# A change to a kernel

A Trainium2 kernel in Tile for eight cores. Each change is traced through the code before it is run; then its result is given, and at the end why.

## The inputs

From the reference program:

~~~python
kernel_name = 'mk_prb_d1_jaxref_r8_455eb1'
~~~

The reference program's inputs, by name, type and shape, before any split over the cores:

~~~text
L0_attn_hidden_states: bfloat16 [1, 1024, 512]
L0_attn_in_proj_w: bfloat16 [18560, 512]
L0_attn_conv_w: bfloat16 [10240, 1, 4]
L0_attn_conv_b: bfloat16 [10240]
L0_attn_dt_bias: bfloat16 [128]
L0_attn_A_log: bfloat16 [128]
L0_attn_D: bfloat16 [128]
L0_attn_norm_w: bfloat16 [8192]
L0_attn_out_proj_w: bfloat16 [512, 8192]
L0_ffn_c1_w: bfloat16 [16, 512]
L0_ffn_c2_w: bfloat16 [1792, 16]
L0_ffn_w1: bfloat16 [1792, 512]
L0_ffn_w2t: bfloat16 [1792, 512]
~~~

## The kernel

This version passes the check below.

~~~python
import concourse.bass as bass
import concourse.tile as tile
from concourse import mybir
from concourse.kernels.custom_comms.mesh import (
    tile_mesh_allgather_device,
    tile_mesh_reducescatter_device,
)
ALL8 = ("core_a", "core_b", "hbm")
BF = mybir.dt.bfloat16
F32 = mybir.dt.float32
ACT = mybir.ActivationFunctionType
ALU = mybir.AluOpType
AX = mybir.AxisListType
P = 128
HID = 512
T = 1024
NC_ = T // P
KK = HID // P
H = 16
HD = 64
DIN = 8192
GRP = 1024
INT = 224
PIECES = (2, 2, 2, 2)
LOOK = 2
GLOOK = 2
def input_shard_spec():
    return {
        "L0_attn_dt_bias": (ALL8,),
        "L0_attn_A_log": (ALL8,),
        "L0_attn_D": (ALL8,),
        "L0_attn_norm_w": (ALL8,),
        "L0_attn_out_proj_w": (None, ALL8),
        "L0_ffn_c2_w": (ALL8, None),
        "L0_ffn_w1": (ALL8, None),
        "L0_ffn_w2t": (ALL8, None),
    }
def kernel(tc, ins, outs):
    nc = tc.nc
    x_d = ins["L0_attn_hidden_states"]
    w_d = ins["L0_attn_in_proj_w"]
    cw_d = ins["L0_attn_conv_w"]
    cb_d = ins["L0_attn_conv_b"]
    out = outs[0]
    pid = nc.sync.partition_id()
    with (
        tc.sbuf_pool(name="const", bufs=1) as cst,
        tc.sbuf_pool(name="raw", bufs=1) as rawp,
        tc.sbuf_pool(name="work", bufs=2) as wk,
        tc.psum_pool(name="ps", bufs=2) as ps,
    ):
        def psA(shape, name, dt=F32):
            return ps.tile(shape, dt, name=name, tag="A", bufs=3)
        def psY(shape, name):
            return ps.tile(shape, F32, name=name, tag="Y", bufs=3)
        def psT(shape, name, dt=BF):
            return ps.tile(shape, dt, name=name, tag="T", bufs=2)
        def r2(shape, name):
            return rawp.tile(shape, BF, name=name, tag="r2", bufs=8)
        ET = mybir.EngineType
        with tc.manual_schedule(engines={ET.SP, ET.Activation}):
            nc.scalar.preload_act_table_set("natural_log_exp_and_others")
            xin = []
            def load_x(g, eng):
                t_ = wk.tile([P, 2, HID], BF, name="xin", tag="xin", bufs=4)
                eng.dma_start(out=t_[:], in_=x_d[0, g * 2 * P:(g + 1) * 2 * P, :].rearrange("(c p) k -> p c k", p=P))
                xin.append(t_)
            load_x(0, nc.scalar)
            load_x(1, nc.scalar)
            wdc = rawp.tile([32, HID], BF, name="wdc")
            wb = r2([P, 2, HID], "wb")
            wxT = cst.tile([P, KK, GRP], BF, name="wxT")
            for k in range(KK):
                nc.sync.dma_start_transpose(out=wxT[:, k, :], in_=w_d[bass.ds(pid * GRP + DIN, GRP), k * P:(k + 1) * P])
            load_x(2, nc.sync)
            load_x(3, nc.sync)
            for i in range(2):
                nc.sync.dma_start(out=wb[:, i, :], in_=w_d[bass.ds(pid * P + (2 * DIN + 1024 * i), P), :])
            nc.sync.dma_start(out=wdc[0:16, :], in_=w_d[bass.ds(pid * H + (2 * DIN + 2048), H), :])
            nc.sync.dma_start(out=wdc[16:32, :], in_=ins["L0_ffn_c1_w"][:, :])
            cwx = cst.tile([P, 8, 4], BF, name="cwx")
            cwb = cst.tile([P, 2, 4], BF, name="cwb")
            cbb = cst.tile([P, 2], BF, name="cbb")
            cbx = cst.tile([P, 8], BF, name="cbx")
            wgT = cst.tile([P, KK, GRP], BF, name="wgT")
            wbT = cst.tile([P, KK, 2, P], BF, name="wbT")
            nc.sync.dma_start(
                out=cwx[:],
                in_=cw_d[bass.ds(pid * GRP, GRP), 0, :].rearrange("(p q) k -> p q k", q=8),
            )
            nc.sync.dma_start(out=cbx[:], in_=cb_d[bass.ds(pid * GRP, GRP)].rearrange("(p q) -> p q", q=8))
            for i in range(2):
                nc.sync.dma_start(out=cwb[:, i, :], in_=cw_d[bass.ds(pid * P + (DIN + 1024 * i), P), 0, :])
                nc.sync.dma_start(out=cbb[:, i:i + 1], in_=cb_d[bass.ds(pid * P + (DIN + 1024 * i), P)].unsqueeze(1))
            for i in range(2):
                nc.sync.dma_start_transpose(out=wbT[:, :, i, :], in_=wb[:, i, :])
            c2 = rawp.tile([112, 2, 2, 16], BF, name="c2")
            for i in range(2):
                nc.sync.dma_start(out=c2[:, :, i, :], in_=ins["L0_ffn_c2_w"].rearrange("(q p) k -> p q k", q=2))
            for k in range(KK):
                nc.sync.dma_start_transpose(out=wgT[:, k, :], in_=w_d[bass.ds(pid * GRP, GRP), k * P:(k + 1) * P])
            w1T = cst.tile([P, KK, INT], BF, name="w1T")
            for k in range(KK):
                nc.sync.dma_start_transpose(out=w1T[:, k, :], in_=ins["L0_ffn_w1"][:, k * P:(k + 1) * P])
            w2 = cst.tile([112, 2, HID], BF, name="w2")
            nc.sync.dma_start(out=w2[:], in_=ins["L0_ffn_w2t"].rearrange("(q p) k -> p q k", q=2))
            wo = [r2([P, GRP], "wo") for _ in range(4)]
            for mb in range(4):
                nc.sync.dma_start(out=wo[mb][:], in_=ins["L0_attn_out_proj_w"][mb * P:(mb + 1) * P, :])
            xres = cst.tile([P, NC_, HID // 8], BF, name="xres")
            nc.sync.dma_start(out=xres[:], in_=x_d[0, :, bass.ds(pid * (HID // 8), HID // 8)].rearrange("(c p) k -> p c k", p=P))
            nw = cst.tile([P, 8], BF, name="nw")
            nc.sync.dma_start(out=nw[:], in_=ins["L0_attn_norm_w"].rearrange("(p q) -> p q", q=8))
        with tc.manual_schedule(engines={ET.Pool, ET.DVE}):
            onesf = cst.tile([P, P], F32, name="onesf")
            nc.vector.memset(onesf[:], 1.0)
            onesb = cst.tile([P, P], BF, name="onesb")
            nc.vector.memset(onesb[:], 1.0)
            def tri(name, cmp, base, pat, mult, src, dt_):
                f = cst.tile([P, P], dt_, name=name)
                nc.gpsimd.affine_select(out=f[:], in_=src[:], compare_op=cmp, fill=0.0,
                                        base=base, pattern=[[pat, P]], channel_multiplier=mult)
                return f
            ident = tri("identb", ALU.is_equal, 0, -1, 1, onesb, BF)
            alog = cst.tile([P, H], BF, name="alog")
            dtb = cst.tile([P, H], BF, name="dtb")
            dD = cst.tile([P, H], BF, name="dD")
            for t_, nm in ((dtb, "L0_attn_dt_bias"), (alog, "L0_attn_A_log"), (dD, "L0_attn_D")):
                nc.gpsimd.dma_start(out=t_[:], in_=ins[nm][:].unsqueeze(0).broadcast_to([P, H]))
            le_f = tri("lef", ALU.is_ge, 0, 1, -1, onesf, F32)
            le_b = tri("leb", ALU.is_ge, 0, 1, -1, onesb, BF)
            gt_f = tri("gtf", ALU.is_gt, 0, -1, 1, onesf, F32)
            gt_b = tri("gtb", ALU.is_gt, 0, -1, 1, onesb, BF)
            mhalf = cst.tile([P, 2], F32, name="mhalf")
            nc.gpsimd.memset(mhalf[:, 0:1], -0.5)
            nc.gpsimd.memset(mhalf[:, 1:2], 0.5)
            eps = cst.tile([P, 1], F32, name="eps")
            nc.vector.memset(eps[:], 1e-5)
            leE = cst.tile([P, P, H], BF, name="leE")
            nc.gpsimd.tensor_copy(out=leE[:], in_=le_b[:].unsqueeze(2).broadcast_to([P, P, H]))
        def cp(eng, out, in_):
            if eng is nc.scalar:
                nc.scalar.copy(out=out, in_=in_)
            else:
                eng.tensor_copy(out=out, in_=in_)
        def transpose_group(srcs, dst, width=P, eng=None, rows=P):
            n = len(srcs)
            pt = psT([P, n, width], "ptr")
            for i, s in enumerate(srcs):
                nc.tensor.transpose(pt[0:rows, i, :], s, ident[0:s.shape[0], 0:s.shape[0]])
            cp(eng or nc.vector, dst, pt[0:rows])
        xnT = cst.tile([P, KK, T], BF, name="xnT")
        mvs = cst.tile([P, 2, 4, 2], F32, name="mvs")
        rss = cst.tile([P, 2, 4], F32, name="rss")
        def ln_stats(c):
            st = wk.tile([P, 6], F32, name="st")
            nc.vector.bn_stats(out=st[:], in_=xin[c // 2][:, c % 2, :])
            nc.vector.bn_aggr(out=mvs[:, c // 4, c % 4, :], in_=st[:])
        def ln_rstd(c, n=2):
            r = rss[:, c // 4, c % 4:c % 4 + n]
            nc.scalar.activation(out=r, in_=mvs[:, c // 4, c % 4:c % 4 + n, 1], func=ACT.Ln, bias=eps[:])
            nc.scalar.activation(out=r, in_=r, func=ACT.Exp, scale=-0.5)
        def ln_apply(c):
            xn = xin[c // 2][:, c % 2, :]
            nc.vector.tensor_scalar(out=xn, in0=xn, scalar1=mvs[:, c // 4, c % 4, 0:1],
                                    scalar2=rss[:, c // 4, c % 4:c % 4 + 1], op0=ALU.subtract, op1=ALU.mult)
        def ln_trans(c, eng=nc.scalar):
            xn = xin[c // 2][:, c % 2, :]
            transpose_group([xn[:, k * P:(k + 1) * P] for k in range(KK)],
                            xnT[:, :, c * P:(c + 1) * P], eng=eng)
        wdcT = cst.tile([P, KK, 32], BF, name="wdcT")
        PAD = 3
        bpre = cst.tile([P, 2, PAD + T], BF, name="bpre")
        nc.vector.memset(bpre[:, :, 0:PAD], 0.0)
        xpre = cst.tile([P, 2, 8 * (PAD + 512)], BF, name="xpre")
        def xp(q, th, a=0, b=PAD + 512):
            return xpre[:, th, q * (PAD + 512) + a:q * (PAD + 512) + b]
        nc.vector.memset(xpre[:, 0, :].rearrange("p (q t) -> p q t", q=8)[:, :, 0:PAD], 0.0)
        cwxf = cst.tile([P, 8, 4], F32, name="cwxf")
        cwbf = cst.tile([P, 2, 4], F32, name="cwbf")
        cbxf = cst.tile([P, 8], F32, name="cbxf")
        dgb = cst.tile([P, 2, 4, P], BF, name="dgb")
        BCT = cst.tile([P, 2, T], BF, name="BCT")
        Btok = cst.tile([P, NC_, P], BF, name="Btok")
        nc.vector.memset(dgb[:, 0], 0.0)
        def warm(n):
            wt = psY([P, 512], "warm")
            for _ in range(n):
                nc.tensor.matmul(wt[:], onesb[:], dgb[:, 0].rearrange("p k f -> p (k f)"), start=True, stop=True)
        def proj1(dst, lhs, th, eng):
            pp = psA([P, 512], "pp")
            for k in range(KK):
                nc.tensor.matmul(pp[:], lhs(k), xnT[:, k, th * 512:(th + 1) * 512],
                                 start=(k == 0), stop=(k == KK - 1))
            cp(eng, dst, pp[:])
        def proj_bc(i, th, eng):
            t0 = th * 512
            proj1(bpre[:, i, PAD + t0:PAD + t0 + 512], lambda k: wbT[:, k, i, :], th, eng)
        def proj_x(q, th, eng):
            proj1(xp(q, th, PAD), lambda k: wxT[:, k, :].rearrange("p (c q) -> p q c", q=8)[:, q, :], th, eng)
        z = cst.tile([P, NC_, H], F32, name="z")
        za = cst.tile([P, NC_, H], F32, name="za")
        dt = cst.tile([P, NC_, H], F32, name="dt")
        Ab = cst.tile([P, H], F32, name="Ab")
        a = cst.tile([P, NC_, H], F32, name="a")
        abf = cst.tile([P, NC_, H], BF, name="abf")
        edec = cst.tile([P, 3, NC_, H], F32, name="edec")
        uhl = cst.tile([P, NC_, 2, 16], BF, name="uhl")
        dtx = cst.tile([P, NC_, H, 8], BF, name="dtx")
        ex = cst.tile([P, NC_, H, 8], BF, name="ex")
        wx_ = cst.tile([P, NC_, H, 8], BF, name="wx_")
        sx = cst.tile([P, NC_, H, 8], BF, name="sx")
        dDx = cst.tile([P, H, 8], BF, name="dDx")
        zps = []
        def dt_proj():
            zp = psA([P, NC_, 32], "zp")
            zps.append(zp)
            for c in range(NC_):
                for k in range(KK):
                    nc.tensor.matmul(zp[:, c, :], xnT[:, k, c * P:(c + 1) * P], wdcT[:, k, :],
                                     start=(k == 0), stop=(k == KK - 1))
        def dt_chain1():
            zp = zps[0]
            nc.vector.tensor_tensor(out=z[:], in0=zp[:, :, 0:16], in1=dtb[:].unsqueeze(1).broadcast_to([P, NC_, H]),
                                    op=ALU.add)
            nc.vector.scalar_tensor_tensor(out=za[:], in0=z[:], scalar=-1.0, in1=z[:], op0=ALU.mult, op1=ALU.min)
            nc.scalar.activation(out=Ab[:], in_=alog[:], func=ACT.Exp)
            nc.scalar.activation(out=za[:], in_=za[:], func=ACT.Exp)
            nc.scalar.activation(out=za[:], in_=za[:], func=ACT.Ln, bias=1.0)
            nc.vector.tensor_copy(out=uhl[:, :, 0, :], in_=zp[:, :, 16:32])
            nc.vector.tensor_tensor(out=uhl[:, :, 1, :], in0=zp[:, :, 16:32], in1=uhl[:, :, 0, :], op=ALU.subtract)
        def dt_chain2():
            nc.vector.scalar_tensor_tensor(out=dt[:], in0=z[:], scalar=0.0, in1=za[:], op0=ALU.max, op1=ALU.add)
            nc.vector.scalar_tensor_tensor(out=a[:], in0=dt[:], scalar=-1.0,
                                           in1=Ab[:].unsqueeze(1).broadcast_to([P, NC_, H]),
                                           op0=ALU.mult, op1=ALU.mult)
            nc.vector.tensor_copy(out=abf[:], in_=a[:])
        def decays():
            cums = psA([P, 3, NC_ * H], "cums")
            af = a[:].rearrange("p c h -> p (c h)")
            nc.tensor.matmul(cums[:, 0, :], le_f[:], af, start=True, stop=True)
            nc.tensor.matmul(cums[:, 1, :], gt_f[:], af, start=True, stop=True)
            nc.tensor.matmul(cums[:, 2, :], onesf[:], af, start=True, stop=True)
            nc.scalar.activation(out=edec[:].rearrange("p s c h -> p s (c h)"), in_=cums[:], func=ACT.Exp)
        def expand():
            nc.vector.tensor_tensor(out=edec[:, 1], in0=edec[:, 1], in1=dt[:], op=ALU.mult)
            for t_, src in ((dtx, dt[:]), (ex, edec[:, 0]), (wx_, edec[:, 1]), (sx, edec[:, 2])):
                nc.gpsimd.tensor_copy(out=t_[:], in_=src.unsqueeze(3).broadcast_to([P, NC_, H, 8]))
            nc.gpsimd.tensor_copy(out=dDx[:], in_=dD[:].unsqueeze(2).broadcast_to([P, H, 8]))
        L = cst.tile([P, NC_, H, P], BF, name="L")
        Rs = {}
        def makeR(c, eng=nc.vector):
            R = wk.tile([P, P, H], BF, name="R", tag="r4", bufs=3)
            eng.tensor_tensor(out=R[:], in0=leE[:], in1=abf[:, c, :].unsqueeze(1).broadcast_to([P, P, H]),
                                    op=ALU.mult)
            Rs[c] = R
        def makeL(c, b):
            df = psY([P, 32, H], "df")
            nc.tensor.matmul(df[:].rearrange("p i h -> p (i h)"), gt_b[:],
                             Rs[c][:, b * 32:(b + 1) * 32, :].rearrange("p i h -> p (i h)"), start=True, stop=True)
            nc.scalar.activation(out=L[:, c, :, b * 32:(b + 1) * 32].rearrange("p h i -> p i h"),
                                 in_=df[:], func=ACT.Exp)
        def conv_consts(i):
            for t_, src in (((cwxf, cwx), (cbxf, cbx)), ((cwbf, cwb),))[i]:
                nc.vector.tensor_copy(out=t_[:], in_=src[:])
        def conv_diag_bc():
            for i in range(2):
                nc.gpsimd.tensor_tensor(out=dgb[:, i], in0=ident[:].unsqueeze(1).broadcast_to([P, 4, P]),
                                        in1=cwbf[:, i, :].unsqueeze(2).broadcast_to([P, 4, P]), op=ALU.mult)
        bcs = {}
        def conv_bc_pe(th, psum):
            t0 = th * 512
            for i in range(2):
                pp = psum([P, 512], "pp")
                for k in range(4):
                    nc.tensor.matmul(pp[:], dgb[:, i, k, :], bpre[:, i, t0 + k:t0 + k + 512],
                                     start=(k == 0), stop=(k == 3))
                bcs[th, i] = pp
        def conv_bc_act(th):
            t0 = th * 512
            for i in range(2):
                nc.scalar.activation(out=BCT[:, i, t0:t0 + 512], in_=bcs[th, i][:], func=ACT.Silu, bias=cbb[:, i:i + 1])
        def b_trans(th):
            nc.sync.dma_start_transpose(out=Btok[:, th * 4:(th + 1) * 4, :], in_=BCT[:, 0, th * 512:(th + 1) * 512])
        def conv_x(q, th, eng=nc.vector):
            if th == 0:
                nc.gpsimd.tensor_copy(out=xp(q, 1, 0, PAD), in_=xp(q, 0, 512))
            ta = wk.tile([P, 2, 512], BF, name="ta", tag="xin", bufs=4)
            tb = wk.tile([P, 2, 512], BF, name="tb", tag="xin", bufs=4)
            for k in range(4):
                one = dict(scalar2=cbxf[:, q:q + 1], op1=ALU.add) if k == 0 else dict(scalar2=None)
                eng.tensor_scalar(out=(ta if k < 2 else tb)[:, k % 2, :], in0=xp(q, th, k, k + 512),
                                  scalar1=cwxf[:, q, k:k + 1], op0=ALU.mult, **one)
            eng.tensor_tensor(out=ta[:], in0=ta[:], in1=tb[:], op=ALU.add)
            nc.gpsimd.tensor_tensor(out=xp(q, th, PAD), in0=ta[:, 0, :], in1=ta[:, 1, :], op=ALU.add)
        xtall = cst.tile([P, NC_, 8, P], BF, name="xtall")
        xts = [xtall[:, c].rearrange("p q (h d) -> p q h d", h=H) for c in range(NC_)]
        xcs = [wxT[:].rearrange("p c (q d) -> p c q d", q=8),
               xpre[:, 0, 0:4 * GRP].rearrange("p (c q d) -> p c q d", c=4, q=8)]
        dgx = {}
        NQ = 4
        def silu_x(q, th, src):
            nc.scalar.activation(out=xcs[th][:, :, q, :], in_=src, func=ACT.Silu, bias=cbx[:, q:q + 1])
        def conv_silu(c, th, nq=8):
            src = xpre[:, th, :].rearrange("p (q t) -> p q t", q=8)[:, 0:nq, PAD + c * P:PAD + (c + 1) * P]
            nc.scalar.activation(out=xcs[th][:, c, 0:nq, :], in_=src, func=ACT.Silu)
        def conv_diag(q):
            if q % 2 == 0:
                dgx[q // 2] = wk.tile([P, 2, 4, P], BF, name="dgx", tag="xin", bufs=4)
            nc.gpsimd.tensor_tensor(out=dgx[q // 2][:, q % 2], in0=ident[:].unsqueeze(1).broadcast_to([P, 4, P]),
                                    in1=cwxf[:, q, :].unsqueeze(2).broadcast_to([P, 4, P]), op=ALU.mult)
        def conv_pe(q, th):
            pp = psA([P, 4, P], "pp")
            for k in range(4):
                nc.tensor.matmul(pp[:].rearrange("p c d -> p (c d)"), dgx[q // 2][:, q % 2, k, :],
                                 xp(q, th, k, k + 512), start=(k == 0), stop=(k == 3))
            silu_x(q, th, pp[:])
        def x_trans(th, cs=range(4)):
            for c in cs:
                nc.sync.dma_start_transpose(out=xtall[:, th * 4 + c], in_=xcs[th][:, c].rearrange("p q d -> p (q d)"))
        uT = cst.tile([32, NC_, P], BF, name="uT")
        c2T = cst.tile([32, 2, 112], BF, name="c2T")
        woT = cst.tile([P, 8, HID], BF, name="woT")
        nwf = cst.tile([P, 8], F32, name="nwf")
        def ffn_weights():
            transpose_group([c2[:, q].rearrange("p i k -> p (i k)") for q in range(2)], c2T[:], width=112, rows=32)
            transpose_group([uhl[:, c].rearrange("p i k -> p (i k)") for c in range(NC_)], uT[:], rows=32,
                            eng=nc.scalar)
        def out_weights(qs):
            if 0 in qs:
                nc.vector.tensor_copy(out=nwf[:], in_=nw[:])
            for q in qs:
                pt = psT([P, 4, P], "ptr")
                for mb in range(4):
                    nc.tensor.transpose(pt[:, mb, :], wo[mb][:].rearrange("p (c q) -> p q c", q=8)[:, q, :], ident[:])
                nc.vector.tensor_scalar(out=woT[:, q, :], in0=pt[:].rearrange("p a b -> p (a b)"),
                                        scalar1=nwf[:, q:q + 1], scalar2=None, op0=ALU.mult)
        def bch(t_, n=8):
            return t_.unsqueeze(1).broadcast_to([P, n, H, 8])
        Ds = {c: {} for c in range(NC_)}
        piece_of = [(p, j, n) for p, n in enumerate(PIECES) for j in range(n)]
        state = {"part": None}
        def rms(c):
            D = Ds[c]
            ms = wk.tile([P, 1], F32, name="ms")
            rr = wk.tile([P, 2], F32, name="rr")
            nc.gpsimd.tensor_scalar(out=ms[:], in0=D["ssq"][:], scalar1=1.0 / GRP, scalar2=1e-5,
                                    op0=ALU.mult, op1=ALU.add)
            nc.gpsimd.tensor_tensor(out=rr[:], in0=ms[:].broadcast_to([P, 2]), in1=mhalf[:], op=ALU.pow)
            D["rr"] = rr
        def state_decay(c):
            if 0 < c < NC_ - 1:
                Sd = wk.tile([P, 8, H, 8], BF, name="Sd", bufs=1)
                nc.gpsimd.tensor_tensor(out=Sd[:], in0=Ds[c]["S"][:], in1=bch(sx[:, c]), op=ALU.mult)
                Ds[c]["Sd"] = Sd
        def cross(c):
            if c == 0:
                return
            t1 = wk.tile([P, 8, H, 8], BF, name="t1")
            for hf in range(2):
                cs = psY([P, 4, H, 8], "cs")
                qs = slice(hf * 4, (hf + 1) * 4)
                nc.tensor.matmul(cs[:].rearrange("p q h d -> p (q h d)"), BCT[:, 1, c * P:(c + 1) * P],
                                 Ds[c]["S"][:, qs].rearrange("p q h d -> p (q h d)"),
                                 start=True, stop=True)
                nc.vector.tensor_tensor(out=t1[:, qs], in0=cs[:], in1=bch(ex[:, c], 4), op=ALU.mult)
            Ds[c]["u"] = t1
        def cross_add(c):
            if c > 0:
                t1 = Ds[c]["u"]
                nc.vector.tensor_tensor(out=t1[:], in0=t1[:], in1=Ds[c]["Dx"], op=ALU.add)
        def ffn_scale(c):
            D = Ds[c]
            hs = wk.tile([P, INT], BF, name="hs")
            nc.vector.tensor_scalar(out=hs[:], in0=D["hm"][:], scalar1=D["rr"][:, 1:2], scalar2=None, op0=ALU.mult)
            D["hs"] = hs
        def new_state(c):
            if c == NC_ - 1:
                return
            D = Ds[c]
            Snew = wk.tile([P, 8, H, 8], BF, name="Sst")
            for hf in range(2):
                dS = psY([P, 512], "dS")
                qs = slice(hf * 4, (hf + 1) * 4)
                nc.tensor.matmul(dS[:], Btok[:, c, :], D["xw"][:, qs].rearrange("p q h d -> p (q h d)"),
                                 start=True, stop=True)
                nc.scalar.copy(out=Snew[:, qs].rearrange("p q h d -> p (q h d)"), in_=dS[:])
            Ds[c + 1]["S"] = Snew
        def state_add(c):
            if 0 < c < NC_ - 1:
                Snew = Ds[c + 1]["S"]
                nc.vector.tensor_tensor(out=Snew[:], in0=Snew[:], in1=Ds[c]["Sd"][:], op=ALU.add)
        def ydiag(c, hf):
            D = Ds[c]
            if hf == 0:
                D["y"] = wk.tile([P, 8, H, 8], BF, name="y")
            y = D["y"]
            Yd = psY([P, 8, 8, 8], "Yd")
            for h in range(8):
                nc.tensor.matmul(Yd[:, h], L[:, c, hf * 8 + h, :], D["xs"][:, :, hf * 8 + h, :],
                                 start=True, stop=True)
            hs = slice(hf * 8, (hf + 1) * 8)
            nc.scalar.copy(out=y[:, :, hs, :].rearrange("p q h d -> p h q d"), in_=Yd[:])
        def ygate(c):
            D = Ds[c]
            y = D["y"]
            nc.vector.tensor_tensor(out=y[:], in0=y[:], in1=(D["u"][:] if c > 0 else D["Dx"]), op=ALU.add)
            nc.vector.tensor_tensor(out=y[:], in0=y[:], in1=D["sg"][:], op=ALU.mult)
        def ysquare(c):
            D = Ds[c]
            sq = wk.tile([P, GRP], BF, name="sq", bufs=1)
            D["ssq"] = wk.tile([P, 1], F32, name="ssq")
            nc.scalar.activation(out=sq[:], in_=D["y"][:].rearrange("p q h d -> p (q h d)"), func=ACT.Square,
                                 accum_out=D["ssq"][:])
        def ytrans(c):
            D = Ds[c]
            yf = D["y"][:].rearrange("p q h d -> p (q h d)")
            D["yT"] = wk.tile([P, 8, P], BF, name="yT")
            transpose_group([yf[:, q * P:(q + 1) * P] for q in range(8)], D["yT"][:], eng=nc.scalar)
        def htrans(c):
            D = Ds[c]
            D["hT"] = wk.tile([112, 2, P], BF, name="hT")
            transpose_group([D["hs"][:, q * 112:(q + 1) * 112] for q in range(2)], D["hT"][:], rows=112, eng=nc.scalar)
        def outproj(c, steps=range(10)):
            D = Ds[c]
            for q in steps:
                if q == 0:
                    D["p1"] = psA([P, HID], "p1")
                if q < 8:
                    nc.tensor.matmul(D["p1"][:], D["yT"][:, q, :], woT[:, q, :], start=(q == 0),
                                     stop=(q == 7 and c >= NC_ - 2))
                else:
                    nc.tensor.matmul(D["p1"][:], D["hT"][:, q - 8, :], w2[:, q - 8, :], start=False, stop=(q == 9))
        def ffn_trans(c, eng):
            D = Ds[c]
            D["hT"] = wk.tile([112, 2, P], BF, name="hT")
            transpose_group([D["hm"][:, q * 112:(q + 1) * 112] for q in range(2)], D["hT"][:], rows=112, eng=eng)
        def ffn_out(c, evac=True):
            D = Ds[c]
            p2 = psA([P, HID], "p2")
            for q in range(2):
                nc.tensor.matmul(p2[:], D["hT"][:, q, :], w2[:, q, :], start=(q == 0), stop=(q == 1))
            D["p2"] = p2
            if evac:
                ffn_evac(c)
        def ffn_evac(c):
            D = Ds[c]
            D["F"] = wk.tile([P, HID], F32, name="F", tag="xin", bufs=4)
            nc.scalar.copy(out=D["F"][:], in_=D["p2"][:])
        def part_sum(c):
            D = Ds.pop(c)
            pc, j, n = piece_of[c]
            if j == 0:
                state["part"] = wk.tile([P, n, HID], BF, name="part")
            part = state["part"]
            nc.vector.scalar_tensor_tensor(out=part[:, j, :], in0=D["p1"][:], scalar=D["rr"][:, 0:1], in1=D["F"][:],
                                           op0=ALU.mult, op1=ALU.add)
            return (c - j, n, part) if j == n - 1 else None
        def ytrans2(c):
            D = Ds[c]
            yf = D["y"][:].rearrange("p q h d -> p (q h d)")
            D["yT"] = wk.tile([P, 8, P], BF, name="yT")
            for i, e in ((0, nc.scalar), (1, nc.vector)):
                transpose_group([yf[:, q * P:(q + 1) * P] for q in range(4 * i, 4 * i + 4)],
                                D["yT"][:, 4 * i:4 * i + 4, :], eng=e)
        def part_out(c):
            D = Ds.pop(c)
            p1 = D["p1"]
            pc, j, n = piece_of[c]
            if j == 0:
                state["part"] = wk.tile([P, n, HID], BF, name="part")
            part = state["part"]
            nc.scalar.activation(out=part[:, j, :], in_=p1[:], func=ACT.Copy, scale=D["rr"][:, 0:1])
            return (c - j, n, part) if j == n - 1 else None
        def xscale(c):
            D = Ds[c]
            xt = xts[c]
            D["xs"] = r2([P, 8, H, 8], "xs")
            nc.vector.tensor_tensor(out=D["xs"][:], in0=xt, in1=bch(dtx[:, c]), op=ALU.mult)
            if c < NC_ - 1:
                D["xw"] = r2([P, 8, H, 8], "xw")
                (nc.vector if c == 0 else nc.gpsimd).tensor_tensor(out=D["xw"][:], in0=xt, in1=bch(wx_[:, c]),
                                                                   op=ALU.mult)
        def dscale(c):
            Ds[c]["Dx"] = xts[c]
            nc.gpsimd.tensor_tensor(out=xts[c], in0=xts[c], in1=bch(dDx[:]), op=ALU.mult)
        def gmat_pe(c):
            tsl = slice(c * P, (c + 1) * P)
            gm = psT([P, P], "gm", F32)
            nc.tensor.matmul(gm[:], BCT[:, 0, tsl], BCT[:, 1, tsl], start=True, stop=True)
            Ds[c]["gm"] = gm
        def gmat_dve(c):
            Gm = wk.tile([P, P], BF, name="Gm")
            nc.vector.tensor_tensor(out=Gm[:], in0=Ds[c]["gm"][:], in1=le_b[:], op=ALU.mult)
            nc.vector.tensor_tensor(out=L[:, c], in0=L[:, c],
                                    in1=Gm[:].unsqueeze(1).broadcast_to([P, H, P]), op=ALU.mult)
        def gmat(c):
            gmat_pe(c)
            gmat_dve(c)
        def gate(c, hf):
            D = Ds[c]
            if hf == 0:
                D["sg"] = r2([P, 8, H, 8], "sg")
            gp = psA([P, 8, 8, 8], "gp")
            for k in range(KK):
                nc.tensor.matmul(gp[:].rearrange("p h d q -> p (h d q)"), xnT[:, k, c * P:(c + 1) * P],
                                 wgT[:, k, hf * 512:(hf + 1) * 512], start=(k == 0), stop=(k == KK - 1))
            nc.scalar.activation(out=D["sg"][:, :, hf * 8:(hf + 1) * 8, :].rearrange("p q h d -> p h d q"),
                                 in_=gp[:], func=ACT.Silu)
        def ffn(c):
            ffn_pe(c)
            ffn_dve(c)
        def ffn_pe(c):
            fp = psA([P, 2, INT], "fp")
            for k in range(KK):
                nc.tensor.matmul(fp[:, 0, :], xnT[:, k, c * P:(c + 1) * P], w1T[:, k, :],
                                 start=(k == 0), stop=(k == KK - 1))
            nc.tensor.matmul(fp[:, 1, :], uT[:, c, :], c2T[:].rearrange("p q c -> p (q c)"),
                             start=True, stop=True)
            Ds[c]["fp"] = fp
        def ffn_dve(c):
            fp = Ds[c]["fp"]
            mx = wk.tile([P, 7], F32, name="mx")
            iv = fp[:, 1, :].rearrange("p (b s) -> p b s", s=32)
            nc.vector.tensor_reduce(out=mx[:], in_=iv, axis=AX.X, op=ALU.max)
            mk = wk.tile([P, 7, 32], BF, name="mk")
            nc.vector.tensor_tensor(out=mk[:], in0=iv, in1=mx[:].unsqueeze(2).broadcast_to([P, 7, 32]), op=ALU.is_ge)
            hm = wk.tile([P, INT], BF, name="hm", bufs=3)
            nc.vector.scalar_tensor_tensor(out=hm[:], in0=fp[:, 0, :], scalar=0.0,
                                           in1=mk[:].rearrange("p b s -> p (b s)"), op0=ALU.max, op1=ALU.mult)
            Ds[c]["hm"] = hm
        GROUPS = [list(range(8))]
        def reduce_piece(c0, n, part):
            mine = wk.tile([P, n, HID // 8], BF, name="mine")
            every = wk.tile([P, n, 8, HID // 8], BF, name="every")
            block = tc.collective(replica_groups=GROUPS, shared_outs=[mine[:], every[:]], shared_ins=[part[:]], sems=1)
            cc = block.__enter__()
            inc = cc.remote_dma_broadcast_einops(
                mine[:], part[:], remote_sem=cc.sems[0], reduce="R p c (S f) -> S p c f", op=ALU.add, sizes={"S": 8})
            return c0, n, part, mine, every, block, cc, inc
        def gather_piece(c0, n, part, mine, every, block, cc, inc):
            nc.gpsimd.tensor_tensor(out=mine[:], in0=mine[:], in1=xres[:, c0:c0 + n], op=ALU.add)
            inc += cc.remote_dma_broadcast_einops(
                every[:], mine[:], remote_sem=cc.sems[0], repeat="R p c f -> S p c R f", sizes={"S": 8})
            cc.wait_inc(cc.sems[0], inc, acquire=[every[:]], acquire_for_writing=[part[:]])
            block.__exit__(None, None, None)
            return c0, n, every[:]
        def store_piece(c0, n, every):
            nc.sync.dma_start(
                out=out[0, c0 * P:(c0 + n) * P, :].rearrange("(c p) m -> p c m", p=P),
                in_=every.rearrange("p c r f -> p c (r f)"))
        TAIL = ((NC_ - 4, 2), (NC_ - 2, 1), (NC_ - 1, 1))
        F8 = HID // 8
        def open_last():
            E = {}
            every = [wk.tile([P, 2, 8, F8], BF, name="every") for _ in range(2)]
            E["every"] = [every[0][:], every[1][:, 0:1], every[1][:, 1:2]]
            box = [wk.tile([P, 2, 9, F8], BF, name="box", tag="r4", bufs=3) for _ in range(2)]
            E["box"] = [box[0][:], box[1][:, 0:1], box[1][:, 1:2]]
            mine = [wk.tile([P, 2, F8], BF, name="mine") for _ in range(2)]
            E["sum"] = [mine[0][:], mine[1][:, 0:1], mine[1][:, 1:2]]
            for j, (c0, n) in enumerate(TAIL):
                nc.gpsimd.tensor_copy(out=E["box"][j][:, :, 8, :], in_=xres[:, c0:c0 + n])
            E["block"] = tc.collective(replica_groups=GROUPS, sems=2 * len(TAIL),
                                       shared_outs=[e[:] for e in every] + [b[:, :, 0:8, :] for b in box])
            E["cc"] = E["block"].__enter__()
            return E
        def send_last(E, j, part):
            cc = E["cc"]
            dst = E["box"][j][:, :, 0:8, :]
            inc = cc.remote_dma_broadcast_einops(dst, part, remote_sem=cc.sems[2 * j],
                                                 rearrange="R p c (S f) -> S p c R f", sizes={"S": 8})
            cc.wait_inc(cc.sems[2 * j], inc, acquire=[dst])
        def sum_last(E, j):
            with nc.allow_low_precision(reason="the slice is rounded once, to the output's type"):
                nc.vector.tensor_reduce(out=E["sum"][j], in_=E["box"][j].rearrange("p c r f -> p c f r"),
                                        axis=AX.X, op=ALU.add)
        def spread_last(E, j):
            cc = E["cc"]
            inc = cc.remote_dma_broadcast_einops(E["every"][j], E["sum"][j], remote_sem=cc.sems[2 * j + 1],
                                                 repeat="R p c f -> S p c R f", sizes={"S": 8})
            cc.wait_inc(cc.sems[2 * j + 1], inc, acquire=[E["every"][j]])
        def close_last(E):
            E["block"].__exit__(None, None, None)
        V, A = nc.vector, nc.scalar
        man = tc.manual_schedule(engines={ET.Pool, ET.PE, ET.Activation, ET.DVE})
        with man:
            warm(14)
            for c in range(2):
                ln_stats(c)
            ln_rstd(0)
            for c in range(2, 4):
                ln_stats(c)
            ln_rstd(2)
            ln_apply(0)
            ln_trans(0)
            warm(2)
            ln_apply(1)
            ln_trans(1)
            warm(2)
            ln_apply(2)
            ln_apply(3)
            ln_trans(2, V)
            warm(2)
            ln_trans(3, V)
            warm(1)
            proj_x(0, 0, A)
            for c in range(4, 8):
                ln_stats(c)
            conv_consts(0)
            proj_x(1, 0, A)
            ln_rstd(4, 4)
            proj_x(2, 0, A)
            conv_x(0, 0)
            proj_x(3, 0, A)
            for c in range(4, 8):
                ln_apply(c)
            transpose_group([wdc[:, k * P:(k + 1) * P] for k in range(KK)], wdcT[:], width=32, eng=A)
            proj_bc(0, 0, A)
            ln_trans(4)
            ln_trans(5)
            proj_bc(1, 0, A)
            ln_trans(6)
            ln_trans(7)
            conv_x(1, 0)
            conv_x(2, 0)
            proj_x(4, 0, A)
            dt_proj()
            dt_chain1()
            proj_x(5, 0, A)
            dt_chain2()
            makeR(0)
            conv_consts(1)
            proj_x(6, 0, A)
            proj_x(7, 0, A)
            makeR(1)
            decays()
            expand()
            makeR(2)
            rest = [lambda i=i: proj_bc(i, 1, A) for i in range(2)]
            rest += [lambda q=q: proj_x(q, 1, V if q in (1, 3, 5) else A) for q in range(8)]
            for c in range(NC_):
                for b in range(4):
                    makeL(c, b)
                    if b % 2 and rest and c * 4 + b > 4:
                        rest.pop(0)()
                if c + 3 < NC_:
                    makeR(c + 3, nc.gpsimd if c in (0, 3) else V)
                conv_x((c + 3) % 8, (c + 3) // 8)
                if c == 2:
                    conv_diag_bc()
                if c == 4:
                    ffn_weights()
            assert not rest
            conv_bc_pe(0, psY)
            conv_silu(0, 0)
            x_trans(0, [0])
            conv_x(3, 1)
            for q in range(NQ, 8):
                conv_diag(q)
            conv_bc_act(0)
            b_trans(0)
            gate(0, 0)
            ffn_pe(0)
            out_weights([0, 1])
            conv_silu(1, 0)
            x_trans(0, [1])
            ffn_dve(0)
            gmat(0)
            gate(0, 1)
            xscale(0)
            dscale(0)
            gate(1, 0)
            conv_silu(2, 0)
            x_trans(0, [2])
            ffn_pe(1)
            gmat(1)
            gate(1, 1)
            xscale(1)
            conv_silu(3, 0)
            x_trans(0, [3])
            ffn_dve(1)
            red = gat = sto = None
            for c in range(NC_ - 2):
                o = c > 0
                state_decay(c)
                new_state(c)
                if o:
                    ysquare(c - 1)
                    rms(c - 1)
                cross(c)
                cross_add(c)
                if c > 1:
                    red = part_out(c - 2)
                if red:
                    gat = reduce_piece(*red)
                    red = None
                ydiag(c, 0)
                if c == 0:
                    conv_pe(4, 1)
                    conv_silu(0, 1, NQ)
                    out_weights([2, 3, 4])
                    conv_pe(5, 1)
                gate(c + GLOOK, 0)
                ydiag(c, 1)
                if c == 0:
                    conv_pe(6, 1)
                    conv_silu(1, 1, NQ)
                    out_weights([5, 6, 7])
                    conv_pe(7, 1)
                ygate(c)
                if o:
                    ffn_scale(c - 1)
                state_add(c)
                dscale(c + 1)
                if o:
                    ytrans(c - 1)
                ffn_pe(c + LOOK)
                if o:
                    htrans(c - 1)
                gate(c + GLOOK, 1)
                gmat_pe(c + LOOK)
                if c < NC_ - 3:
                    ffn_dve(c + LOOK)
                    gmat_dve(c + LOOK)
                    xscale(c + LOOK)
                if c == 0:
                    conv_silu(2, 1, NQ)
                    conv_silu(3, 1, NQ)
                    x_trans(1)
                    conv_bc_pe(1, psA)
                    conv_bc_act(1)
                    b_trans(1)
                if sto:
                    store_piece(*sto)
                    sto = None
                if gat:
                    sto = gather_piece(*gat)
                    gat = None
                if 0 < c < NC_ - 3:
                    outproj(c - 1)
            c = NC_ - 2
            ysquare(c - 1)
            state_decay(c)
            cross(c)
            ytrans(c - 1)
            rms(c - 1)
            new_state(c)
            outproj(c - 2, range(4))
            ffn_trans(c, A)
            gmat_dve(c + 1)
            xscale(c + 1)
            dscale(c + 1)
            if sto:
                store_piece(*sto)
                sto = None
            ends = open_last()
            outproj(c - 2, range(4, 10))
            state_add(c)
            ffn_scale(c - 1)
            htrans(c - 1)
            ydiag(c, 0)
            ydiag(c, 1)
            cross_add(c)
            ffn_dve(c + 1)
            cross(c + 1)
            ydiag(c + 1, 0)
            ffn_out(c, False)
            ffn_trans(c + 1, A)
            red = part_out(c - 2)
            assert red is None
            ygate(c)
            outproj(c - 1, range(4))
            ydiag(c + 1, 1)
            ffn_evac(c)
            outproj(c - 1, range(4, 10))
            cross_add(c + 1)
            _, _, part = part_out(c - 1)
            send_last(ends, 0, part[:])
            ygate(c + 1)
            ytrans2(c)
            ffn_out(c + 1, False)
            ysquare(c)
            rms(c)
            outproj(c, range(4))
            ffn_evac(c + 1)
            ytrans2(c + 1)
            outproj(c, range(4, 8))
            ysquare(c + 1)
            part_sum(c)
            part = state["part"]
            send_last(ends, 1, part[:, 0:1])
            rms(c + 1)
            sum_last(ends, 0)
            spread_last(ends, 0)
            outproj(c + 1, range(8))
            store_piece(*TAIL[0], ends["every"][0])
            part_sum(c + 1)
            send_last(ends, 2, part[:, 1:2])
            sum_last(ends, 1)
            spread_last(ends, 1)
            store_piece(*TAIL[1], ends["every"][1])
            sum_last(ends, 2)
            spread_last(ends, 2)
            close_last(ends)
            store_piece(*TAIL[2], ends["every"][2])
~~~

## The check

Each version is built for the chip and then run in the instruction-level simulator with its race detector on. The run must end, and the outputs must be finite and agree with the reference within bounds. A version can fail by a data race, a semaphore race, a deadlock, NaN or inf, wrong values, a read of memory that it has not written, or a refusal by the build. The simulator fills memory that was never written with NaN and refuses most reads of bytes that still belong to an earlier tile. Tile gives a tile its slot at its first write; tiles of one tag take their slots in the order in which the code first writes them, while other ready work may be reordered; a deadlock over slots is found when the kernel is built.

## Change 1, to the kernel above

~~~diff
--- before.py
+++ after.py
@@ -364,6 +364,8 @@
                                  Ds[c]["S"][:, qs].rearrange("p q h d -> p (q h d)"),
                                  start=True, stop=True)
                 nc.vector.tensor_tensor(out=t1[:, qs], in0=cs[:], in1=bch(ex[:, c], 4), op=ALU.mult)
+                if hf == 0 and c < NC_ - 2:
+                    ytrans_pe(c - 1)
             Ds[c]["u"] = t1
         def cross_add(c):
             if c > 0:
@@ -412,11 +414,20 @@
             D["ssq"] = wk.tile([P, 1], F32, name="ssq")
             nc.scalar.activation(out=sq[:], in_=D["y"][:].rearrange("p q h d -> p (q h d)"), func=ACT.Square,
                                  accum_out=D["ssq"][:])
+        def ytrans_pe(c):
+            D = Ds[c]
+            yf = D["y"][:].rearrange("p q h d -> p (q h d)")
+            pt = psT([P, 8, P], "ptr")
+            for q in range(8):
+                nc.tensor.transpose(pt[:, q, :], yf[:, q * P:(q + 1) * P], ident[:])
+            D["yTp"] = pt
+        def ytrans_act(c):
+            D = Ds[c]
+            D["yT"] = wk.tile([P, 8, P], BF, name="yT")
+            nc.scalar.copy(out=D["yT"][:], in_=D["yTp"][:])
         def ytrans(c):
-            D = Ds[c]
-            yf = D["y"][:].rearrange("p q h d -> p (q h d)")
-            D["yT"] = wk.tile([P, 8, P], BF, name="yT")
-            transpose_group([yf[:, q * P:(q + 1) * P] for q in range(8)], D["yT"][:], eng=nc.scalar)
+            ytrans_pe(c)
+            ytrans_act(c)
         def htrans(c):
             D = Ds[c]
             D["hT"] = wk.tile([112, 2, P], BF, name="hT")
@@ -642,7 +653,7 @@
             for c in range(NC_):
                 for b in range(4):
                     makeL(c, b)
-                    if b % 2 and rest and c * 4 + b > 4:
+                    if c > 0 and rest and (b == 1 or b == 3 and c % 2 == 0):
                         rest.pop(0)()
                 if c + 3 < NC_:
                     makeR(c + 3, nc.gpsimd if c in (0, 3) else V)
@@ -651,6 +662,8 @@
                     conv_diag_bc()
                 if c == 4:
                     ffn_weights()
+                if c >= 5:
+                    out_weights({5: [0], 6: [1, 2], 7: [3, 4]}[c])
             assert not rest
             conv_bc_pe(0, psY)
             conv_silu(0, 0)
@@ -662,12 +675,11 @@
             b_trans(0)
             gate(0, 0)
             ffn_pe(0)
-            out_weights([0, 1])
             conv_silu(1, 0)
             x_trans(0, [1])
+            gate(0, 1)
             ffn_dve(0)
             gmat(0)
-            gate(0, 1)
             xscale(0)
             dscale(0)
             gate(1, 0)
@@ -699,26 +711,27 @@
                 if c == 0:
                     conv_pe(4, 1)
                     conv_silu(0, 1, NQ)
-                    out_weights([2, 3, 4])
                     conv_pe(5, 1)
+                    out_weights([5])
                 gate(c + GLOOK, 0)
                 ydiag(c, 1)
                 if c == 0:
                     conv_pe(6, 1)
                     conv_silu(1, 1, NQ)
-                    out_weights([5, 6, 7])
+                    out_weights([6])
                     conv_pe(7, 1)
-                ygate(c)
+                    out_weights([7])
                 if o:
                     ffn_scale(c - 1)
+                ygate(c)
                 state_add(c)
                 dscale(c + 1)
                 if o:
-                    ytrans(c - 1)
+                    ytrans_act(c - 1)
                 ffn_pe(c + LOOK)
+                gate(c + GLOOK, 1)
                 if o:
                     htrans(c - 1)
-                gate(c + GLOOK, 1)
                 gmat_pe(c + LOOK)
                 if c < NC_ - 3:
                     ffn_dve(c + LOOK)
~~~

### Trace

1. Hunks in order.
- `cross`: after the hf=0 multiply it calls `ytrans_pe(c - 1)` when c<6. This touches PSUM tag T and y(c-1).
- `ytrans` is split into `ytrans_pe` (T tile `pt`, stored as `yTp`) and `ytrans_act` (tile yT).
- The pop condition for `rest` changes. `out_weights` for q=0..4 moves into the makeL loop, touching T, nwf, woT and `wo`.
- `gate(0, 1)` moves ahead of `ffn_dve(0)`, touching tag A and sg.
- At c=0, `out_weights` 5, 6 and 7 are spread out. The last one now follows `conv_pe(7, 1)`.
- `ffn_scale` moves before `ygate`, and `gate(c + GLOOK, 1)` before `htrans`.

2. Does `assert not rest` hold? `rest` has 2+8=10 entries. Pops are c=1:1, c=2:2, c=3:1, c=4:2, c=5:1, c=6:2, c=7:1, which sum to 10. The list is empty exactly at the last trip.

3. Are later pops still before their readers? `proj_x(q,1)` is pop number q+3. For q=0 that is c=2, and `conv_x(0,1)` runs at c=5. q=1 is popped at c=3 and used at c=6. q=2 is pop 5, at c=4, used at c=7. q=3 is pop 6, at c=4, used after the loop. q=7 is pop 10, at c=7, and `conv_pe(7,1)` comes later. `conv_silu(0,0)` overwrites wxT through `xcs[0]` only after the loop, when the last reader has been issued. Tile orders that WAR.

4. Coverage of `out_weights`: [0], [1,2], [3,4], [5], [6], [7]. Each q appears once, and `if 0 in qs` fills nwf at c=5, before any scaling. `ident` is older. `wo` and `nw` come by DMA on the sync queue into slots that are free from the start, because r2 has wb plus four wo in 8 slots. woT is first read by `outproj(0)` at c=1, after q=7. All eight slices are written by then.

5. T tiles of `out_weights` in the makeL loop: each `pt` is [P,4,P] bf16, 1 KiB, and is evacuated by the very next DVE operation in `out_weights`. At c=7 two tiles use two slots. Ahead of them on DVE is `conv_x(2,1)`, which waits for xin slots freed by Pool adds. Those adds do not wait on T. No cycle here.

6. `gate(0,1)` earlier: A tiles are gp(0,0), fp(0), gp(0,1), three for three slots. The gp tiles are drained on Activation and fp(0) by `ffn_dve(0)`, which is next on DVE and needs nothing from a fourth A tile. The order of r2 first writes stays sg0, xs0, xw0, sg1.

7. The tight place is r2 with `out_weights([7])` now late. Before xs1 the live tiles are wo×4, sg0, xs0, xw0 and sg1 (in wb's slot), eight in all. xs1 on DVE therefore waits for xw0, which is last read by the PE in `new_state(0)`. The PE reaches that with no DVE work later than xs1: `gmat_pe(1)` is issued before it, and A holds gp(1,0), fp(1) and gp(1,1). So xs1 gets a slot. xw1 on Pool waits for xs0, last read by `ydiag(0,1)`. sg2 on Activation, in `gate(2,0)`, comes after xw1 and then needs a `wo` slot, hence the transposes of q=7.

8. Can the PE reach q=7 while Activation is stopped at sg2? Activation has already drained conv4 and conv5, since `silu_x` for both precedes `gate(2,0)`, and Yd(0,0) too. DVE passes xs1 and then `ffn_dve(1)`, freeing fp(1). The A tiles then are gp(2,0) held, conv6 held and conv7 held, exactly `bufs=3`. The old order needed only two before q=7. No fourth A tile precedes `out_weights([7])`. Y holds Yd(0,1) only, because dS×2 and Yd(0,0) were copied earlier in the Activation order.

9. T and DVE in that window: gm(1) was read by `gmat_dve(1)` before xs1. Tiles q=5, 6 and 7 are drained by DVE multiplies that precede `ygate(0)`, which is the first DVE operation to need Activation's Yd copy. `conv_pe(7,1)` reads dgx[3], made on Pool by `conv_diag` ahead of xw1, so Pool waiting at xw1 does not hold it. After q=7 the four wo slots are free, sg2 is written, and Activation drains conv6 and conv7. The suspected deadlock closes with zero spare slots in A.

10. `cross(1)`: `ytrans_pe(0)` reads y(0). Its last writer is `ygate(0)`, emitted in trip 0, so the RAW dependency is recorded. Does the PE wait on a DVE operation behind it? DVE order is `ygate(0)`, `ffn_dve(2)`, `gmat_dve(2)`, xs2, then the t1 multiply of `cross(1)`. The read waits only on the first. The name `ytrans_pe` is a closure defined before any call to `cross`.

11. T lifetime: `pt` is [P,8,P] bf16 = 2048 B, one bank. It is held from `cross(c)` to `ytrans_act(c-1)`. Between these the PE issues cross hf=1, `new_state` work already done, `ydiag` ×2, `gate` and, for c≥1, no `out_weights`. None of them uses T. htrans then takes a second tile, and `gmat_pe(c+2)` takes the next after `ytrans_act`. At c=3 it is the same, with gm(4) already drained by `gmat_dve(4)`.

12. Last loop trip, c=5: `ytrans_pe(4)` runs (5<6), then act, htrans, and gm(7), which stays held to the tail. In the tail `cross(6)` and `cross(7)` skip the call, and `ytrans(5)` does both halves through the second slot. For c=1..5 the pairs are 0..4, so no `yTp` is missing or doubled. `Ds.pop(c - 2)` leaves c-1 intact.

13. Transpose rules: eight bf16 transposes fill disjoint, even, aligned parts of one bank. The Trainium skill's PSUM page says a 2-byte transpose overwrites and clears the bank's bits. Nothing accumulates in this tile, so no partial sum is lost. Activation reads PSUM and writes SBUF, which is legal.

14. `ffn_scale(c-1)` before `ygate(c)`: it needs rr from Pool `rms(c-1)`, which needs ssq from Activation's `ysquare(c-1)`. Both are issued early in the trip, and neither depends on `ygate(c)`. Pool ahead of `rms(1)` has xw3, whose r2 slot comes from earlier tiles (xs0, sg0, wo). This closes.

15. A holds gp(.,0), fp, gp(.,1). p1(c-2) was drained by `part_out(c-2)` at the start of the trip. fp(c+2) is drained by `ffn_dve(c+2)`, with DVE ahead of it needing Activation's dS and Yd copies and Pool's results. At c=5 fp(7) stays held; gp(7,0) and gp(7,1) drain, and the tail's p1 tiles find the same two slots as in the old order. sg's first write is still the hf=0 half.

16. Weighing: values are unchanged and every moved read follows its writer. The riskiest spot is the wait of sg2 on `wo` with A filled by gp, conv6 and conv7. It is closed by `bufs=3` in `psA` and by `conv_pe(7, 1)` being the last A tile before `out_weights([7])`. The riskiest new access is the PE read of y(c-1) in `cross`, closed by `ygate(c)` of the previous trip. The forecast is a pass, with a slot deadlock as the residual risk.

Verdict before the run: it passes the check (chance of passing: 86 in 100).

### Result

The version passed the check.

## Why change 1 passed

A near version deadlocked:

~~~text
concourse.bass_interp.DeadlockException: Deadlock detected!
Tile sg_916 (needed by I-922, InstActivation from kernel.py::519) is waiting for a slot of tag 'r2' of pool 'raw' (bufs=8); all of that tag's slots are held by sg_785, sg_835, wo_158, wo_159, wo_160, wo_161, xs_861, xw_863.
Tile fp_961 (needed by I-962, InstMatmult from kernel.py::527) is waiting for a slot of tag 'A' of pool 'ps' (bufs=3); all of that tag's slots are held by gp_917, pp_933, pp_946.
If the tiles on a line above must be live at the same time, raise bufs= for their tag or give some of them another tag.
[cut]
~~~

From that version to this one:

~~~diff
--- before.py
+++ after.py
@@ -663,4 +663,6 @@
                 if c == 4:
                     ffn_weights()
+                if c >= 5:
+                    out_weights({5: [0], 6: [1, 2], 7: [3, 4]}[c])
             assert not rest
             conv_bc_pe(0, psY)
@@ -674,5 +676,4 @@
             gate(0, 0)
             ffn_pe(0)
-            out_weights([0, 1])
             conv_silu(1, 0)
             x_trans(0, [1])
@@ -711,7 +712,6 @@
                     conv_pe(4, 1)
                     conv_silu(0, 1, NQ)
-                    out_weights([2])
                     conv_pe(5, 1)
-                    out_weights([3])
+                    out_weights([5])
                 gate(c + GLOOK, 0)
                 ydiag(c, 1)
@@ -719,9 +719,7 @@
                     conv_pe(6, 1)
                     conv_silu(1, 1, NQ)
-                    out_weights([4])
+                    out_weights([6])
                     conv_pe(7, 1)
-                    out_weights([5])
-                if c == 1:
-                    out_weights([6, 7])
+                    out_weights([7])
                 if o:
                     ffn_scale(c - 1)
~~~

The tight place is trip c=0, when Activation reaches the first write of sg for chunk 2 in `gate(c + GLOOK, 0)`. The eight `r2` slots then hold sg0, sg1, xs1, xw1 and the four `wo` tiles. sg0 and xs1 cannot be freed first, because `ygate(0)` and `ydiag(1, ...)` come later, so sg2 needs a `wo` slot. Those are freed only when the PE has done the transposes of q=7.

While Activation waits, it drains nothing. The PE can take three tag A tiles (gp for chunk 2, conv 6, conv 7), exactly `bufs=3`. In this version `out_weights([7])` stands directly after `conv_pe(7, 1)`, before any fourth A tile. It uses tag T, which DVE drains ahead of `ygate(c)`, so the PE gets through.

The near version left `out_weights([6, 7])` to `if c == 1:`. Ahead of it on the PE is `ffn_pe(c + LOOK)` of c=0. The message shows that cycle: sg_916 waits on `r2` with wo_158 to wo_161 held, and fp_961 waits on A behind gp_917, pp_933 and pp_946. That sg_785 and sg_835 are sg0 and sg1, and xs_861 and xw_863 are xs1 and xw1, is likely from their order. The rule is slot counting in the code, confirmed by the message.

The trace in hindsight. The forecast was right. Steps 7 and 8 decided it: sg2 needs a `wo` slot, and the PE reaches q=7 with gp(2,0), conv6 and conv7 filling A. The near version's message lists those same three A holders and the four `wo` tiles. Recounted: ten pops (1+2+1+2+1+2+1), eight `r2` holders, three A tiles, five `ytrans_pe` calls in the loop (chunks 0 to 4). One detail is false. Step 14 says that the slot of xw3 comes from xs0, sg0 and `wo`. By count, xw1 has used the slot freed by xs0 or xw0, and sg2, xs2, xw2 and sg3 use up four freed slots. From sg0 to xw3, leaving out xs0 and xw0, ten tiles are then first written for eight slots (sg0, sg1, xs1, xw1, sg2, xs2, xw2, sg3, xs3, xw3), so two must be free: sg0 and one more, the earliest being xw1, last read by the PE in `new_state(1)`. That read is at the start of trip c=1, ahead of xw3, so the step's conclusion still holds. The result settles the residual doubt in step 16, a slot deadlock, and the closures of steps 9, 11 and 15 for the build and simulator; no chip run is shown.

To carry over. When the last read of tiles that hold pool slots is moved later on the PE, count, tag by tag, the undrained PSUM tiles the PE must hold at once to reach that read while the draining engine is stopped waiting for one of those slots; no tag's count may exceed its `bufs`.
